# Expert phase: GpSimd gather and scatter issue unrolled, offsets taken straight from the routing tables, and the ScalarE block loop unrolled to match

A Trainium2 kernel in raw Bass, reviewed for correctness before it was run.

## The reference

~~~python
import numpy as np
import jax
import jax.numpy as jnp
def _softmax(x, axis=-1):
    return jax.nn.softmax(x, axis=axis)
def _gelu(x):
    return jax.nn.gelu(x, approximate=True)
def _silu(x):
    return jax.nn.silu(x)
def _sigmoid(x):
    return jax.nn.sigmoid(x)
def _layernorm(x, axis=-1, eps=1e-05):
    m = jnp.mean(x, axis=axis, keepdims=True)
    v = jnp.var(x, axis=axis, keepdims=True)
    return (x - m) / jnp.sqrt(v + eps)
def _scatter_add(tgt, idx, src, axis=0):
    return tgt.at[idx].add(src)
def _segment_sum(src, seg, n):
    return jax.ops.segment_sum(src, seg, n)
kernel_name = 'mk_metaformer_d1_conv_nhwc1024_r4_d81d26'
def setup_inputs(seed: int=0):
    np.random.seed(seed)
    _w = jnp.asarray
    def _rec_inputs():
        import jax
        import jax.numpy as jnp
        _gk = jax.random.key(seed)
        x = -0.000125 + 0.9999 * jax.random.normal(jax.random.fold_in(_gk, 1), (1, 64, 32, 256), jnp.float32)
        return x
    x = _rec_inputs()
    def _L0_conv_setup():
        import jax, jax.numpy as jnp
        import numpy as np
        H = 8
        EPS = 1e-05
        def _ln(x, g, b):
            m = jnp.mean(x, axis=-1, keepdims=True)
            v = jnp.mean((x - m) ** 2, axis=-1, keepdims=True)
            return (x - m) * jax.lax.rsqrt(v + EPS) * g + b
        key = jax.random.key(seed)
        B, d_m, n, L, p_d = (1, 64, 32, 256, 32)
        ks = jax.random.split(key, 12)
        s = 0.02
        return {'msa': jax.random.normal(ks[0], (B, d_m, n, L), jnp.float32), 'pairs': jax.random.normal(ks[1], (B, n, n, p_d), jnp.float32), 'ln_m_g': jnp.ones((d_m,), jnp.float32), 'ln_m_b': jnp.zeros((d_m,), jnp.float32), 'ln_p_g': jnp.ones((p_d,), jnp.float32), 'ln_p_b': jnp.zeros((p_d,), jnp.float32), 'Wq': jax.random.normal(ks[2], (d_m, d_m), jnp.float32) * s, 'Wk': jax.random.normal(ks[3], (d_m, d_m), jnp.float32) * s, 'Wv': jax.random.normal(ks[4], (d_m, d_m), jnp.float32) * s, 'Wg': jax.random.normal(ks[5], (d_m, d_m), jnp.float32) * s, 'bg': jnp.zeros((d_m,), jnp.float32), 'Wb': jax.random.normal(ks[6], (p_d, H), jnp.float32) * s, 'Wo': jax.random.normal(ks[7], (d_m, d_m), jnp.float32) * s, 'bo': jnp.zeros((d_m,), jnp.float32)}
    _L0_conv_all = _L0_conv_setup()
    _L0_conv_in = {k: v for k, v in _L0_conv_all.items() if k in ('pairs', 'ln_m_g', 'ln_m_b', 'ln_p_g', 'ln_p_b', 'Wq', 'Wk', 'Wv', 'Wg', 'bg', 'Wb', 'Wo', 'bo')}
    del _L0_conv_all
    def _L0_ffn_setup():
        import jax, jax.numpy as jnp
        import numpy as np
        TOP_K = 2
        key = jax.random.key(seed)
        ks = jax.random.split(key, 8)
        B, S, D, I, E = (4, 512, 256, 512, 8)
        scale = 0.02
        return {'hidden_states': jax.random.normal(ks[0], (B, S, D), dtype=jnp.float32), 'router_w': jax.random.normal(ks[1], (D, E), dtype=jnp.float32) * scale, 'router_b': jnp.zeros((E,), dtype=jnp.float32), 'gate_w': jax.random.normal(ks[2], (E, D, I), dtype=jnp.float32) * scale, 'gate_b': jnp.zeros((E, I), dtype=jnp.float32), 'up_w': jax.random.normal(ks[3], (E, D, I), dtype=jnp.float32) * scale, 'up_b': jnp.zeros((E, I), dtype=jnp.float32), 'down_w': jax.random.normal(ks[4], (E, I, D), dtype=jnp.float32) * scale, 'down_b': jnp.zeros((E, D), dtype=jnp.float32)}
    _L0_ffn_all = _L0_ffn_setup()
    _L0_ffn_in = {k: v for k, v in _L0_ffn_all.items() if k in ('router_w', 'router_b', 'gate_w', 'gate_b', 'up_w', 'up_b', 'down_w', 'down_b')}
    del _L0_ffn_all
    return {'x': x, 'L0_conv_pairs': _L0_conv_in['pairs'], 'L0_conv_ln_m_g': _L0_conv_in['ln_m_g'], 'L0_conv_ln_m_b': _L0_conv_in['ln_m_b'], 'L0_conv_ln_p_g': _L0_conv_in['ln_p_g'], 'L0_conv_ln_p_b': _L0_conv_in['ln_p_b'], 'L0_conv_Wq': _L0_conv_in['Wq'], 'L0_conv_Wk': _L0_conv_in['Wk'], 'L0_conv_Wv': _L0_conv_in['Wv'], 'L0_conv_Wg': _L0_conv_in['Wg'], 'L0_conv_bg': _L0_conv_in['bg'], 'L0_conv_Wb': _L0_conv_in['Wb'], 'L0_conv_Wo': _L0_conv_in['Wo'], 'L0_conv_bo': _L0_conv_in['bo'], 'L0_ffn_router_w': _L0_ffn_in['router_w'], 'L0_ffn_router_b': _L0_ffn_in['router_b'], 'L0_ffn_gate_w': _L0_ffn_in['gate_w'], 'L0_ffn_gate_b': _L0_ffn_in['gate_b'], 'L0_ffn_up_w': _L0_ffn_in['up_w'], 'L0_ffn_up_b': _L0_ffn_in['up_b'], 'L0_ffn_down_w': _L0_ffn_in['down_w'], 'L0_ffn_down_b': _L0_ffn_in['down_b']}
def reference(x, L0_conv_pairs, L0_conv_ln_m_g, L0_conv_ln_m_b, L0_conv_ln_p_g, L0_conv_ln_p_b, L0_conv_Wq, L0_conv_Wk, L0_conv_Wv, L0_conv_Wg, L0_conv_bg, L0_conv_Wb, L0_conv_Wo, L0_conv_bo, L0_ffn_router_w, L0_ffn_router_b, L0_ffn_gate_w, L0_ffn_gate_b, L0_ffn_up_w, L0_ffn_up_b, L0_ffn_down_w, L0_ffn_down_b):
    import jax
    import jax.numpy as jnp
    def _L0_conv_ref(msa, pairs, ln_m_g, ln_m_b, ln_p_g, ln_p_b, Wq, Wk, Wv, Wg, bg, Wb, Wo, bo):
        import jax, jax.numpy as jnp
        import numpy as np
        H = 8
        EPS = 1e-05
        def _ln(x, g, b):
            m = jnp.mean(x, axis=-1, keepdims=True)
            v = jnp.mean((x - m) ** 2, axis=-1, keepdims=True)
            return (x - m) * jax.lax.rsqrt(v + EPS) * g + b
        B, d_m, n, L = msa.shape
        dh = d_m // H
        sqrt_c = jnp.sqrt(jnp.asarray(dh, msa.dtype))
        x = _ln(jnp.transpose(msa, (0, 3, 2, 1)), ln_m_g, ln_m_b)
        p = _ln(pairs, ln_p_g, ln_p_b)
        bias = jnp.transpose(jnp.einsum('bijc,ch->bijh', p, Wb), (0, 3, 1, 2))[:, None]
        def heads(y):
            return jnp.transpose(y.reshape(B, L, n, H, dh), (0, 1, 3, 2, 4))
        q = heads(x @ Wq)
        k = heads(x @ Wk)
        v = heads(x @ Wv)
        g = jax.nn.sigmoid(heads(x @ Wg + bg))
        scores = jnp.einsum('blhnd,blhmd->blhnm', q, k) / sqrt_c + bias
        w = jax.nn.softmax(scores, axis=-1)
        attn = g * jnp.einsum('blhnm,blhmd->blhnd', w, v)
        attn = jnp.transpose(attn, (0, 1, 3, 2, 4)).reshape(B, L, n, d_m)
        out = attn @ Wo + bo
        return jnp.transpose(out, (0, 3, 2, 1))
    def _L0_ffn_ref(hidden_states, router_w, router_b, gate_w, gate_b, up_w, up_b, down_w, down_b):
        import jax, jax.numpy as jnp
        import numpy as np
        TOP_K = 2
        B, S, D = hidden_states.shape
        E = router_w.shape[1]
        x = hidden_states.reshape(-1, D)
        T = x.shape[0]
        logits = x @ router_w + router_b
        probs = jax.nn.softmax(logits, axis=-1)
        top_v, top_i = jax.lax.top_k(probs, TOP_K)
        top_v = top_v / jnp.sum(top_v, axis=-1, keepdims=True)
        weights = jnp.zeros((T, E), dtype=x.dtype).at[jnp.arange(T)[:, None], top_i].set(top_v)
        gate = jnp.einsum('td,edi->eti', x, gate_w) + gate_b[:, None, :]
        up = jnp.einsum('td,edi->eti', x, up_w) + up_b[:, None, :]
        h = jax.nn.silu(gate) * up
        expert_out = jnp.einsum('eti,eid->etd', h, down_w) + down_b[:, None, :]
        y = jnp.einsum('te,etd->td', weights, expert_out)
        return y.reshape(B, S, D)
    def _gn(v, G=32, eps=1e-05):
        B_, H_, W_, C_ = v.shape
        g = v.reshape(B_, H_, W_, G, C_ // G)
        m = jnp.mean(g, axis=(1, 2, 4), keepdims=True)
        s = jnp.var(g, axis=(1, 2, 4), keepdims=True)
        return ((g - m) / jnp.sqrt(s + eps)).reshape(v.shape)
    def _ln_c(v, eps=1e-06):
        m = jnp.mean(v, axis=-1, keepdims=True)
        s = jnp.var(v, axis=-1, keepdims=True)
        return (v - m) / jnp.sqrt(s + eps)
    def _ln_t(v, eps=1e-05):
        m = jnp.mean(v, axis=-1, keepdims=True)
        s = jnp.var(v, axis=-1, keepdims=True)
        return (v - m) / jnp.sqrt(s + eps)
    def _to_tokens(v):
        B_, H_, W_, C_ = v.shape
        return v.reshape(B_, H_ * W_, C_)
    def _from_tokens(t, like):
        return t.reshape(like.shape)
    x = x + _L0_conv_ref(_ln_c(x), L0_conv_pairs, L0_conv_ln_m_g, L0_conv_ln_m_b, L0_conv_ln_p_g, L0_conv_ln_p_b, L0_conv_Wq, L0_conv_Wk, L0_conv_Wv, L0_conv_Wg, L0_conv_bg, L0_conv_Wb, L0_conv_Wo, L0_conv_bo)
    t = _to_tokens(x)
    t = t + _L0_ffn_ref(_ln_t(t), L0_ffn_router_w, L0_ffn_router_b, L0_ffn_gate_w, L0_ffn_gate_b, L0_ffn_up_w, L0_ffn_up_b, L0_ffn_down_w, L0_ffn_down_b)
    x = _from_tokens(t, x)
    return x
_drawn_inputs = setup_inputs
def setup_inputs(seed=0):
    import zlib
    import numpy as np
    out = dict(_drawn_inputs(seed))
    spreads = {'L0_conv_ln_m_g': (1.0, 0.6),
     'L0_conv_ln_m_b': (0.0, 0.8),
     'L0_conv_ln_p_g': (1.0, 0.6),
     'L0_conv_ln_p_b': (0.0, 0.8),
     'L0_conv_bg': (0.0, 0.8),
     'L0_conv_bo': (0.0, 0.1),
     'L0_ffn_router_b': (0.0, 0.1),
     'L0_ffn_gate_b': (0.0, 0.8),
     'L0_ffn_up_b': (0.0, 0.8),
     'L0_ffn_down_b': (0.0, 0.1)}
    factors = {'L0_conv_pairs': 8.0,
     'L0_conv_Wq': 8.0,
     'L0_conv_Wk': 8.0,
     'L0_conv_Wv': 8.0,
     'L0_conv_Wg': 8.0,
     'L0_conv_Wb': 8.0,
     'L0_conv_Wo': 8.0,
     'L0_ffn_gate_w': 3.21,
     'L0_ffn_up_w': 3.181,
     'L0_ffn_down_w': 3.036}
    for name, (base, spread) in spreads.items():
        noise = np.random.default_rng([zlib.crc32(name.encode()), seed]).standard_normal(out[name].shape)
        drawn = base * np.exp(spread * noise) if base else spread * noise
        out[name] = jnp.asarray(drawn.astype(out[name].dtype))
    for name, factor in factors.items():
        out[name] = (out[name] * factor).astype(out[name].dtype)
    return out
~~~

## The kernel before

This version passed the check below.

Parts that the change does not touch are left out, as marked.

~~~python
import concourse.bass as bass
from concourse import mybir
from contextlib import ExitStack
D_MODEL = 64
N_SEQ = 32
L_COL = 256
HEADS = 8
D_HEAD = D_MODEL // HEADS
P_DIM = 32
EXPERTS = 8
FF = 512
P = 128
N_HALF = N_SEQ // 2
QUADS = N_HALF // 4
L_HALF = L_COL // 2
GROUP = 4
CHUNK = 16
PAIR = 2 * CHUNK
PAIRS = L_COL // PAIR
TOK = CHUNK * N_SEQ
VCOL = GROUP * D_HEAD + GROUP
Q_SCALE = float(D_HEAD) ** -0.5
TOKENS = D_MODEL * N_SEQ
TILES = TOKENS // P
TOP_K = 2
SLOTS = P
BLOCKS = (TOKENS * TOP_K + EXPERTS * (SLOTS - 1)) // SLOTS
BODY = (BLOCKS - 3) // 4
W_EXP = 2 * 2 * FF + (FF // P) * L_COL
W_PIECE = W_EXP // 3
ASSIGN = TILES * TOP_K
PIECES = 4
PIECE = ASSIGN // PIECES
EPS_COL = 1e-6
EPS_TOK = 1e-5
def build(nc, x, pairs, ln_m_g, ln_m_b, ln_p_g, ln_p_b, Wq, Wk, Wv, Wg, bg, Wb, Wo, bo,
          router_w, router_b, gate_w, gate_b, up_w, up_b, down_w, down_b, out):
    fp32, fp16, i32 = mybir.dt.float32, mybir.dt.float16, mybir.dt.int32
    ALU, ACT, AX = mybir.AluOpType, mybir.ActivationFunctionType, mybir.AxisListType
    ctx = ExitStack()
    with ctx:
        def sb(name, shape, dt=fp32):
            return ctx.enter_context(nc.sbuf_tensor(name, shape, dt))
        def sem(name):
            return ctx.enter_context(nc.semaphore(name))
# ... lines 46 to 73 left out
        head_mask = sb("head_mask", [P, GROUP])
        small = sb("small", [P, 218])
        small_i = sb("small_i", [P, 2], i32)
        maxes = sb("maxes", [P, 4, CHUNK])
# ... lines 78 to 81 left out
        bank = [ctx.enter_context(nc.psum_tensor(f"bank{i}", [P, 512], fp32)) for i in range(8)]
# ... lines 83 to 105 left out
        bn2 = g_pre[:, 128:320].rearrange("p (n s) -> p n s", s=12)
        mv = small[:, 0:32].rearrange("p (n s) -> p n s", s=2)
        neg_mean = g_pre[:, 96:112]
        g_col, b_col, bo_col, qb_col, kb_col = (small[:, 144 + i:145 + i] for i in range(5))
        v_tile = [v_exp[:, i, :].rearrange("p (s g l c) -> p s g l c", s=2, g=2, c=VCOL) for i in range(2)]
        gate_v = [gate[:, i, :].rearrange("p (s q c) -> p s q c", s=2, q=4) for i in range(2)]
        N_TABLES = 11
        N_PAR, N_CENTER, N_ONES, N_PREP = 17, 5, 2 * 2 * (1 + GROUP), 3 + 2 + GROUP + 5
        var_col, sd_col, rs_col, tmp_col = (small[:, 32 + 16 * i:48 + 16 * i] for i in range(4))
        sum_tok, var_tok, sd_tok = (small[:, 96 + 16 * i:112 + 16 * i] for i in range(3))
        rs_tok, tmp_tok = (small[:, 160 + 16 * i:176 + 16 * i] for i in range(2))
        rw_sb = small[:, 192:208].rearrange("p (c e) -> p c e", c=2)
        rb_row = small[:, 208:216]
        spare_row = small[:, 216:217]
        minus_mean = att[:].rearrange("p q c v -> p (q c v)")[:, 0:P]
        wo_half = g_pre[:, 128:192]
# ... lines 122 to 132 left out
        ws_flat = w_stage[:].rearrange("p k w -> p (k w)")
        def two(flat, at, size, dt=None, parts=None):
            out2 = []
            for i in range(2):
# ... lines 137 to 139 left out
            return out2
        xg = two(ws_flat, 0, L_COL)
        x_hi = two(ws_flat, 512, P, fp16, 2)
        x_lo = two(ws_flat, 768, P, fp16, 2)
        y_sum = two(ws_flat, 1024, L_COL)
        yw = two(ws_flat, 1536, L_COL)
        h_sb = two(ws_flat, 2048, FF)
        g_sum = two(ve_flat, 0, FF)
# ... lines 148 to 151 left out
        r_place = se_flat.bitcast(fp16).rearrange("p (a t) -> p a t", a=ASSIGN)
        r_values = ve_flat[:, 0:ASSIGN * 3 * BLOCKS // 2].bitcast(fp16).rearrange("p (a t) -> p a t", a=ASSIGN)
        r_block = ve_flat[:, 1872:1872 + ASSIGN * BLOCKS // 2].bitcast(fp16).rearrange("p (a t) -> p a t", a=ASSIGN)
        r_iota128 = att_t[:, 0:128].bitcast(i32)
        iota_f = att_t[:, 128:256]
        r_thr = att_t[:, 256:272].bitcast(i32)
        thr_f = att_t[:, 272:288]
        r_tid = att_t[:, 288:304].bitcast(i32)
        tid_f = att_t[:, 304:320]
        r_rev = att_t[:, 320:328].bitcast(i32)
        rev_f = att_t[:, 328:336]
        an_flat = att_n[:].rearrange("p c v -> p (c v)")
        at_flat = att[:].rearrange("p q c v -> p (q c v)")
        r_logit = an_flat[:, 0:128].rearrange("p (n e) -> p n e", n=TILES)
        r_top = an_flat[:, 128:384].rearrange("p (k n e) -> p k n e", k=TOP_K, n=TILES)
        r_mark = an_flat[:, 384:512].rearrange("p (n e) -> p n e", n=TILES)
        r_sel = at_flat[:, 0:64].bitcast(fp16)
        r_incl = at_flat[:, 64:128].bitcast(fp16)
        r_keep, r_slot = at_flat[:, 128:256], at_flat[:, 256:384]
        r_rest = at_flat[:, 384:512].rearrange("p (n e) -> p n e", n=TILES)
        r_tmp = proj[:, 0:256].rearrange("p (k n e) -> p k n e", k=TOP_K, n=TILES)
        r_slots, r_w = proj[:, 256:288], proj[:, 288:320]
        r_m1, r_m2, r_first, r_exp, r_den = (proj[:, 320 + 16 * i:336 + 16 * i] for i in range(5))
        r_p, r_b = (proj[:, 400 + 32 * i:432 + 32 * i] for i in range(2))
        r_one8, r_nb = proj[:, 496:504], proj[:, 504:512]
        r_cum, r_base = g_pre[:, 480:488], g_pre[:, 488:496]
        rw_pad = maxes[:].rearrange("p a l -> p (a l)").rearrange("p (c e) -> p c e", c=2)
        logit_t = ve_flat[:, 0:TOK]
        r_cmp = k_hi[:].bitcast(fp32)[:, 0:128].rearrange("p (e k) -> p e k", e=EXPERTS)
        r_ints = q_hi[:].bitcast(i32)
        r_wh, r_wl = q_lo[:, 0:ASSIGN], q_lo[:, ASSIGN:2 * ASSIGN]
        r_ecmp = g_pre[:, 0:BLOCKS * EXPERTS].rearrange("p (b e) -> p b e", b=BLOCKS)
        r_tab = k_lo[:].bitcast(fp32)
        g_idx = [r_ints[:, 128 + i:129 + i] for i in range(2)]
        s_idx = [r_ints[:, 130 + i:131 + i] for i in range(2)]
        ga_flat = gate[:].rearrange("p a b -> p (a b)")
        t_gather, t_scatter, t_expert = (ga_flat[:, 64 * i:64 * i + BLOCKS].bitcast(i32) for i in range(3))
        t_weight = ga_flat[:, 192:192 + BLOCKS]
        def steps(eng, signal):
            count = [0]
            def step(ins):
                ins.then_inc(signal, 1)
                count[0] += 1
                eng.wait_ge(signal, count[0])
                return count[0]
            return step
        names = """
            const_p const_v dve_step x_in0 x_in1 x_in2 x_in3 par_in pairs_in pair_par_in r_in
            w_in0 w_in1 w_in2 w_prep ones_ready wide_ready pair_v pool_pair root_in root_out table_loaded
            stats_ready mean_ready negm_ready xcol_dve xcol_act cen_ready sq_ready
            ztok_ready zhi_ready zlo_ready zlo_last ztr_ready zst0 zst1 zst_last
            pe_prep pe_bias vec_copied bias_copied
            zpair_ready q_ps k_ps g_ps v_ps s_ps av_ps at_ps wo_ps
            qf_ready qh_ready kf_ready kh_ready q_lo_ready k_lo_ready qexp_hi_ready qexp_lo_ready
            max_ready sub_ready exp_ready et_ready vt_ready rden_ready norm_ready vb_ready
            gpre_ready gate_ready att_ready att_hi_ready att_lo_ready att_t_ready x1_ready w_hi_done w_lo_done
            rw_ready rt_ps rt_sb logit_ps lt_ready lt_ps rs_ready xn_act xn_pool rows_out x1_out
            route_p sel_ready route_ps shift_ready prob_ready den_ready wfirst_ready w_ready
            block_ready values_pool place_ready tab_ps tables_ready bias_rows up_rows zero_ready pad_out
            gcol_ready scol_ready x_got0 x_got1 xt_ps xh_ready xl_ready gu_ps gadd_ready silu_ready uadd_ready
            h_ready ht_ps hh_ready hl_ready y_ps yadd_ready y_ready y_scattered""".split()
        s = {n: sem(n) for n in names}
        token_rows = nc.dram_tensor("token_rows", (TOKENS, L_COL), fp32, kind="Internal").ap()
        block = ctx.enter_context(nc.Block())
        x_view = x[0].rearrange("d (h n) l -> h d n l", h=2)
        @block.sync
        def _(sp):
            for q in range(QUADS):
                for h in range(2):
                    sp.dma_start(x_rows[64 * h:64 * h + 64, 4 * q:4 * q + 4, :],
                                 x_view[h, :, 4 * q:4 * q + 4, :]).then_inc(s[f"x_in{q}"], 16)
            for h in range(2):
                rows = slice(64 * h, 64 * h + 64)
                for k, w in enumerate((Wq, Wk, Wv, Wg)):
                    sp.dma_start(w_raw[rows, 64 * k:64 * k + 64], w).then_inc(s["par_in"], 16)
                for col, v in ((g_col, ln_m_g), (b_col, ln_m_b), (bo_col, bo)):
                    sp.dma_start(col[rows, :], v.rearrange("(d a) -> d a", a=1)).then_inc(s["par_in"], 16)
                sp.dma_start(wo_half[rows, :], Wo).then_inc(s["par_in"], 16)
            sp.dma_start(bg_row, bg.partition_broadcast(P)).then_inc(s["par_in"], 16)
            sp.dma_start(rw_sb, router_w.rearrange("(c p) e -> p c e", p=P)).then_inc(s["r_in"], 16)
            sp.dma_start(rb_row, router_b.partition_broadcast(P)).then_inc(s["r_in"], 16)
            for e in range(EXPERTS):
                parts = (gate_w[e].rearrange("(c p) i -> p c i", p=P), up_w[e].rearrange("(c p) i -> p c i", p=P),
                         down_w[e].rearrange("(c p) l -> p c l", p=P))
                for k in range(3):
                    if e >= 1:
                        sp.wait_ge(s["w_hi_done"], 3 * (e - 1) + k + 1)
                        sp.wait_ge(s["w_lo_done"], 3 * (e - 1) + k + 1)
                    c = 2 if k < 2 else 4
                    sp.dma_start(w_stage[:, k, :].rearrange("p (c i) -> p c i", c=c),
# ... lines 242 to 251 left out
            sp.dma_start(down_b_all, down_b.rearrange("e l -> (e l)").partition_broadcast(P)).then_inc(s["bias_rows"], 16)
            r_view = token_rows.rearrange("(d h n) l -> h d n l", h=2, n=N_HALF)
            for part in range(2):
                if part == 0:
# ... lines 256 to 268 left out
            for part in range(2):
                if part == 1:
                    sp.wait_ge(s["x_got0"], 16)
                half = slice(EXPERTS * FF // 2 * part, EXPERTS * FF // 2 * (part + 1))
                sp.dma_start(up_b_all[:, half], up_rows[half].partition_broadcast(P)).then_inc(s["up_rows"], 16)
            sp.wait_ge(s["x1_out"], 64)
            sp.wait_ge(s["pad_out"], 16)
            sp.wait_ge(s["y_scattered"], 16 * BLOCKS)
        @block.gpsimd
        def _(pool):
# ... lines 279 to 303 left out
            def prepare_weights():
                pool.wait_ge(s["par_in"], 16 * N_PAR)
                prep(pool.tensor_scalar(w_fold[:, 0:128], w_raw[:, 0:128], g_col, None, ALU.mult))
                prep(pool.tensor_scalar(w_fold[:, 384:448], w_raw[:, 192:256], g_col, None, ALU.mult))
                for h in range(GROUP):
                    c0 = (GROUP * D_HEAD + D_HEAD) * h
                    prep(pool.tensor_scalar(
                        w_fold[:, 128:384].rearrange("p (g r) -> p g r", g=2)[:, :, c0:c0 + D_HEAD],
                        w_raw[:, 128:192].rearrange("p (g r) -> p g r", g=2)[:, :, 8 * h:8 * h + 8],
                        g_col, None, ALU.mult))
            def split_weights():
                prep(pool.tensor_tensor(w_lo[0:64, :], w_fold[0:64, :], w_hi[0:64, :], ALU.subtract))
                prep(pool.tensor_scalar(wo_half, wo_half, 0.5, None, ALU.mult))
                prep(pool.tensor_copy(wo_parts[:, 0, :], wo_half))
                prep(pool.tensor_tensor(wo_parts[0:64, 1, :], wo_half[0:64, :], wo_parts[0:64, 0, :], ALU.subtract))
# ... lines 319 to 340 left out
            def weights_low(e, pieces):
                for k in pieces:
                    pool.wait_ge(s["w_hi_done"], 3 * e + k + 1)
                    hi = w_exp[:, bass.ds(e * 2 * W_EXP + k * W_PIECE, W_PIECE)]
                    lo = w_exp[:, bass.ds(e * 2 * W_EXP + W_EXP + k * W_PIECE, W_PIECE)]
                    pool.tensor_tensor(lo, w_stage[:, k, :], hi, ALU.subtract).then_inc(s["w_lo_done"], 1)
            def pool_step(j, first=False, last=False):
# ... lines 348 to 368 left out
            pool_step(1)
            with pool.Fori(0, PAIRS // 2 - 2) as i:
                pool_step(2 * i + 2)
                pool_step(2 * i + 3)
# ... lines 373 to 392 left out
            table(pool.iota(r_rev, pattern=[[-1, EXPERTS]], base=EXPERTS, channel_multiplier=0))
            table(pool.memset(r_keep, 1.0))
            table(pool.memset(r_keep.rearrange("p (e n) -> p e n", e=EXPERTS)[:, :, 0:1], 0.0))
            table(pool.memset(r_one8, 1.0))
            assert n_r[0] == N_TABLES
            pool.wait_ge(s["rs_ready"], 1)
            for n in range(TILES - 4, TILES):
                pool.tensor_scalar(xn[:, n, :], x_rows[:, n, :], mv[:, n, 0:1], rs_col[:, n:n + 1],
                                   ALU.subtract, ALU.mult).then_inc(s["xn_pool"], 1)
            pool.wait_ge(s["prob_ready"], 1)
            pool.tensor_scalar(r_den, r_exp, 1.0, None, ALU.add).then_inc(s["den_ready"], 1)
            weight = steps(pool, s["w_ready"])
            pool.wait_ge(s["wfirst_ready"], 1)
            weight(pool.tensor_tensor(r_w[:, TILES:2 * TILES], r_exp, r_w[:, 0:TILES], ALU.mult))
            weight(pool.tensor_copy(r_wh, r_w))
            weight(pool.tensor_tensor(r_wl, r_w, r_wh, ALU.subtract))
            pool.wait_ge(s["block_ready"], 1)
            for piece in range(PIECES):
                if piece == PIECES // 2:
                    pool.tensor_tensor(r_values[:, TILES:, 0:BLOCKS], r_block[:, TILES:, :],
                                       tid_f.unsqueeze(2).broadcast_to([P, TILES, BLOCKS]), ALU.mult)                        .then_inc(s["values_pool"], 1)
                cols = slice(PIECE * piece, PIECE * (piece + 1))
                for part, w in ((1, r_wh), (2, r_wl)):
                    pool.tensor_tensor(r_values[:, cols, BLOCKS * part:BLOCKS * (part + 1)], r_block[:, cols, :],
                                       w[:, cols].unsqueeze(2).broadcast_to([P, PIECE, BLOCKS]), ALU.mult)\
                        .then_inc(s["values_pool"], 1)
            pool.wait_ge(s["tables_ready"], 1)
            pool.wait_ge(s["rows_out"], 64)
            pool.wait_ge(s["x1_out"], 64)
            pool.wait_ge(s["pad_out"], 16)
            hold, one_word = [small[0:1, 152 + i:153 + i] for i in range(4)], t_weight[0:1, 0:1]
            def gather(turn, par, first=False):
                b = 2 * turn + par
                if not first:
                    pool.wait_ge(s["xt_ps"], b - 1)
                    pool.wait_ge(s[f"x_got{par}"], 16 * turn)
                    pool.wait_ge(s["gcol_ready"], b)
                    pool.tensor_tensor(hold[0], one_word, one_word, ALU.mult)
                pool.tensor_copy(g_idx[par], t_gather[:, bass.ds(b, 1)]).then_inc(s["gcol_ready"], 1)
                pool.wait_ge(s["gcol_ready"], b + 1)
                pool.tensor_tensor(hold[1], one_word, one_word, ALU.mult)
                pool.indirect_dma_start(xg[par], None, token_rows, bass.IndirectOffsetOnAxis(g_idx[par], 0))\
                    .then_inc(s[f"x_got{par}"], 16)
            def scatter(b, par, first=False):
                if not first:
                    pool.wait_ge(s["y_scattered"], 16 * b)
                    pool.wait_ge(s["scol_ready"], b)
                    pool.tensor_tensor(hold[2], one_word, one_word, ALU.mult)
                pool.tensor_copy(s_idx[par], t_scatter[:, bass.ds(b, 1)]).then_inc(s["scol_ready"], 1)
                pool.wait_ge(s["scol_ready"], b + 1)
                pool.wait_ge(s["y_ready"], b + 1)
                pool.tensor_tensor(hold[3], one_word, one_word, ALU.mult)
                pool.indirect_dma_start(out, bass.IndirectOffsetOnAxis(s_idx[par], 0), yw[par], None,
                                        compute_op=ALU.add).then_inc(s["y_scattered"], 16)
            gather(0, 0, first=True)
            gather(0, 1, first=True)
            gather(1, 0)
            gather(1, 1)
            scatter(0, 0, first=True)
            with pool.Fori(0, 2 * BODY - 1) as i:
                gather(i + 2, 0)
                scatter(2 * i + 1, 1)
                gather(i + 2, 1)
                scatter(2 * i + 2, 0)
            gather(2 * BODY + 1, 0)
            for b in range(4 * BODY - 1, BLOCKS):
                scatter(b, b % 2)
        @block.tensor
        def _(pe):
            def keep_warm(count, free_bank=bank[7]):
                for _ in range(count):
                    pe.matmul(free_bank[:], ident_h[:], ones_h[:].unsqueeze(1).broadcast_to([P, 4, P]),
                              start=True, stop=True)
            def fold_vectors():
                pe.wait_ge(s["wide_ready"], 1)
                for h in range(2):
                    for k in range(2):
                        pe.matmul(bank[7][64 * h:64 * h + 64, k:k + 1], w_raw[0:64, 64 * k:64 * k + 64],
                                  b_col[0:64, :], start=True, stop=True)
                pe.wait_ge(s["r_in"], 32)
                for c in range(2):
                    pe.matmul(bank[7][:, 8:16], minus_mean, rw_sb[:, c, :], start=(c == 0), stop=(c == 1))
                pe.matmul(bank[7][:, 128:256], b_wide, w_raw[0:64, 128:256], start=True, stop=True)\
                    .then_inc(s["pe_prep"], 1)
            def pair_bias():
                pe.wait_ge(s["pair_v"], 3)
                out_v = bank[2][0:32, 0:HEADS * N_SEQ].rearrange("p (h i) -> p h i", i=N_SEQ)
                for i in range(N_SEQ):
                    mm = pe.matmul(out_v[:, :, i], pr[2][:, i, :], wb_sb, start=True, stop=True)
                mm.then_inc(s["pe_bias"], 1)
            def centre(q):
                if q == 1:
                    pe.wait_ge(s["xcol_act"], 4)
                else:
                    pe.wait_ge(s["xcol_dve"], 4 * max(q, 1))
                if q == 0:
                    pe.wait_ge(s["const_v"], N_CENTER)
# ... lines 490 to 524 left out
            SC = [[bank[0], bank[1]], [bank[2], bank[3]]]
            PJ = [bank[4], bank[5]]
            MS = bank[7]
# ... lines 528 to 644 left out
            pe_step(1, 1, second=True)
            with pe.Fori(0, PAIRS // 2 - 2) as i:
                pe_step(2 * i + 2, 0)
                pe_step(2 * i + 3, 1)
# ... lines 649 to 719 left out
            GU = [[bank[0], bank[1]], [bank[2], bank[3]]]
            XT, HT, YB = bank[4], bank[5], bank[6]
# ... lines 722 to 724 left out
            def weights_of(par):
                return pe.snap(expert_reg[par], min_val=0, max_val=EXPERTS - 1) * (2 * W_EXP)
            def tokens_in(turn, par, first=False):
                b = 2 * turn + par
                pe.wait_ge(s[f"x_got{par}"], 16 * (turn + 1))
                if not first:
                    pe.wait_ge(s["xl_ready"], b)
                for c in range(2):
                    mm = pe.transpose(XT[:, P * c:P * c + P], xg[par][:, P * c:P * c + P], ident[:])
                mm.then_inc(s["xt_ps"], 1)
            def hidden(b, par, k, e, first=False):
                if k == 0:
                    pe.wait_ge(s["xl_ready"], b + 1)
                if not first:
                    pe.wait_ge(s["gadd_ready"] if k == 0 else s["uadd_ready"], b - 1)
                n = 0
                for xs, w in ((x_hi, 0), (x_hi, 1), (x_lo, 0)):
                    for c in range(2):
# ... lines 743 to 745 left out
                        n += 1
                mm.then_inc(s["gu_ps"], 1)
            def hidden_turned(b, par, first=False):
                pe.wait_ge(s["h_ready"], b + 1)
# ... lines 750 to 754 left out
            def down(b, par, e, first=False):
# ... lines 756 to 759 left out
                for c in range(4):
                    for hs, w in ((h_hi, 0), (h_lo, 0), (h_hi, 1)):
                        mm = pe.matmul(YB[:, 0:L_COL], hs[par][:, c, :],
                                       w_exp[:, w * W_EXP + 2 * W_PIECE + c * L_COL:][:, bass.ds(e, L_COL)],
                                       start=(n == 0), stop=(n == 11))
                        n += 1
                mm.then_inc(s["y_ps"], 1)
            def pe_block(turn, par, first=False, more=2):
                b = 2 * turn + par
                if more >= 1:
                    e1 = weights_of(1 - par)
# ... lines 771 to 775 left out
                if more >= 2:
                    load_expert(b + 2, par)
                    tokens_in(turn + 1, par)
                down(b, par, e0, first=first)
            pe.wait_ge(s["tables_ready"], 1)
# ... lines 781 to 788 left out
            pe_block(0, 0, first=True)
            with pe.Fori(0, BODY) as i:
                pe_block(2 * i, 1)
                pe_block(2 * i + 1, 0)
                pe_block(2 * i + 1, 1)
                pe_block(2 * i + 2, 0)
            pe_block(2 * BODY, 1, more=1)
            pe_block(2 * BODY + 1, 0, more=0)
        @block.scalar
        def _(act):
# ... lines 799 to 872 left out
            def weights_high(e, k):
                act.wait_ge(s[f"w_in{k}"], 16 * (e + 1))
                act.activation(w_exp[:, bass.ds(e * 2 * W_EXP + k * W_PIECE, W_PIECE)], w_stage[:, k, :],
                               ACT.Copy).then_inc(s["w_hi_done"], 1)
            def turned_out(j, last=False):
# ... lines 878 to 908 left out
            act_step(1, 1, second=True)
            with act.Fori(0, PAIRS // 2 - 2) as i:
                act_step(2 * i + 2, 0)
                act_step(2 * i + 3, 1)
# ... lines 913 to 928 left out
            tokens_out(1, 0)
            tokens_out(1, 1)
            tokens_out(1, 2)
            tokens_out(1, 3)
            root(6, sd_col, var_col)
            act.wait_ge(s["logit_ps"], 1)
            act.activation(logit_t, bank[4][:], ACT.Copy).then_inc(s["lt_ready"], 1)
            act.wait_ge(s["rs_ready"], 1)
            for n in range(TILES - 4):
                normalised(n)
            act.wait_ge(s["shift_ready"], 1)
            act.activation(r_exp, r_exp, ACT.Exp).then_inc(s["prob_ready"], 1)
            act.activation(sd_tok[:, 1:2], sd_tok[:, 0:1], ACT.Silu).then_inc(s["table_loaded"], 1)
            def tokens_high(b, par, first=False):
                act.wait_ge(s["xt_ps"], b + 1)
                if not first:
                    act.wait_ge(s["gu_ps"], 2 * (b - 1))
                act.activation(x_hi[par], bank[4][:, 0:L_COL].rearrange("p (c t) -> p c t", c=2),
                               ACT.Copy).then_inc(s["xh_ready"], 1)
            def silu(b, par, first=False):
                act.wait_ge(s["gadd_ready"], b + 1)
                if not first:
                    act.wait_ge(s["h_ready"], b - 1)
                act.activation(g_silu[par], g_sum[par], ACT.Silu).then_inc(s["silu_ready"], 1)
            def hidden_high(b, par, first=False):
                act.wait_ge(s["ht_ps"], b + 1)
                act.activation(h_hi[par], bank[5][:].rearrange("p (c t) -> p c t", c=4),
                               ACT.Copy).then_inc(s["hh_ready"], 1)
            def weigh(b, par, first=False):
                act.wait_ge(s["yadd_ready"], b + 1)
                if not first:
                    act.wait_ge(s["scol_ready"], b)
                act.activation(yw[par], y_sum[par], ACT.Copy, scale=t_weight[:, bass.ds(b, 1)])\
                    .then_inc(s["y_ready"], 1)
            def act_block(b, par, first=False, more=2):
                hidden_high(b, par, first=first)
                if more >= 1:
                    silu(b + 1, 1 - par, first=first)
                if more >= 2:
                    tokens_high(b + 2, par)
                weigh(b, par, first=first)
            tokens_high(0, 0, first=True)
            tokens_high(1, 1, first=True)
            silu(0, 0, first=True)
            act_block(0, 0, first=True)
            with act.Fori(0, BODY) as i:
                for k in range(4):
                    act_block(4 * i + k + 1, (k + 1) % 2)
            act_block(BLOCKS - 2, 1, more=1)
            act_block(BLOCKS - 1, 0, more=0)
        @block.vector
        def _(dve):
            step = steps(dve, s["dve_step"])
            n_v = [0]
            def const(ins):
                ins.then_inc(s["const_v"], 1)
                n_v[0] += 1
            def rsqrt(k, y, v, sd, t, ready):
                dve.wait_ge(s["root_out"], k + 1)
                step(dve.reciprocal(y, sd))
                step(dve.tensor_tensor(t, v, y, ALU.mult))
                step(dve.tensor_tensor(t, t, y, ALU.mult))
                step(dve.tensor_scalar(t, t, -0.5, 1.5, ALU.mult, ALU.add))
                last = dve.tensor_tensor(y, y, t, ALU.mult)
                if ready:
                    last.then_inc(ready, 1)
                else:
                    step(last)
            const(dve.memset(ones_h[:], 1.0))
            step(dve.memset(minus_mean, -1.0 / L_COL))
            const(dve.memset(center, 0.0))
            dve.wait_ge(s["const_v"], 2)
            for h in range(2):
                const(dve.memset(center[64 * h:64 * h + 64, 64 * h:64 * h + 64], -1.0 / D_MODEL))
            dve.wait_ge(s["const_v"], 4)
            dve.wait_ge(s["const_p"], 9)
            const(dve.tensor_tensor(center, center, ident[:], ALU.add))
            assert n_v[0] == N_CENTER
            step(dve.tensor_scalar(small_i[:, 1:2], small_i[:, 0:1], 3, 3, ALU.logical_shift_right, ALU.bitwise_and))
            step(dve.tensor_copy(small[:, 150:151], small_i[:, 1:2]))
            for h in range(GROUP):
                step(dve.tensor_scalar(head_mask[:, h:h + 1], small[:, 150:151], float(h), None, ALU.is_equal))
            dve.wait_ge(s["pairs_in"], 16)
            step(dve.tensor_reduce(pair_s[:, 0:32], pr[0], AX.X, ALU.add))
            dve.tensor_scalar(pair_s[:, 0:32], pair_s[:, 0:32], 1.0 / P_DIM, None, ALU.mult).then_inc(s["pair_v"], 1)
            def statistics(rows, done):
                for n in rows:
# ... lines 1016 to 1030 left out
            dve.wait_ge(s["mean_ready"], N_HALF)
            dve.tensor_scalar(var_col, mv[:, :, 1], EPS_COL, None, ALU.add).then_inc(s["root_in"], 1)
            dve.wait_ge(s["root_in"], 2)
            rsqrt(1, rs_col, var_col, sd_col, tmp_col, None)
            dve.scalar_tensor_tensor(out=neg_mean, in0=mv[:, :, 0], scalar=-1.0, in1=rs_col, op0=ALU.mult,
                                     op1=ALU.mult).then_inc(s["negm_ready"], 1)
# ... lines 1037 to 1044 left out
            for q in range(QUADS):
# ... lines 1046 to 1051 left out
                dve.wait_ge(s["root_in"], q + 3)
                rsqrt(q + 2, rs_tok, var_tok, sd_tok, tmp_tok, None)
                for h in range(2):
                    if q >= 1:
# ... lines 1056 to 1066 left out
                if q == 3:
                    dve.wait_ge(s["pe_prep"], 1)
                    step(dve.tensor_scalar(qb_col, bank[7][:, 0:1], Q_SCALE, None, ALU.mult))
                    step(dve.tensor_copy(kb_col, bank[7][:, 1:2]))
                    step(dve.tensor_copy(v_row[:], bank[7][:, 128:192]))
# ... lines 1072 to 1088 left out
            def pair_tokens(j, first=False):
                if not first:
                    dve.wait_ge(s["v_ps"], 4 * j)
                src = z_stack[:].rearrange("p l n -> p (l n)")[:, bass.ds(j * (PAIR * N_SEQ), PAIR * N_SEQ)]
                dve.tensor_copy(z_pair[:].bitcast(fp32), src.bitcast(fp32)).then_inc(s["zpair_ready"], 1)
            def soften(j, c, first=False):
# ... lines 1095 to 1101 left out
                for g in range(2):
                    dve.wait_ge(s["max_ready"], 4 * j + 2 * c + g + 1)
                    dve.tensor_tensor(s_exp[:, c, g, :].rearrange("p (l m) -> p l m", l=CHUNK),
                                      bank[2 * c + g][:].rearrange("p (l m) -> p l m", l=CHUNK),
                                      maxes[:, 2 * c + g, :].unsqueeze(2).broadcast_to([P, CHUNK, N_SEQ]),
                                      ALU.subtract).then_inc(s["sub_ready"], 1)
            def turn(j, c, first=False):
                dve.wait_ge(s["exp_ready"], 2 * j + c + 1)
                if not first:
# ... lines 1111 to 1147 left out
            def spread_queries(j, first=False):
                if first:
                    dve.wait_ge(s["qh_ready"], 1)
                    for h in range(GROUP):
                        dve.tensor_scalar(q_exp[:, 0, :, h, :], q_hi[:].rearrange("p (l n) -> p l n", l=CHUNK),
                                          head_mask[:, h:h + 1], None, ALU.mult).then_inc(s["qexp_hi_ready"], 1)
                dve.wait_ge(s["q_lo_ready"], j + 1)
                if not first:
                    dve.wait_ge(s["s_ps"], 2 * j)
                for h in range(GROUP):
                    dve.tensor_scalar(q_exp[:, 1, :, h, :], q_lo[:].rearrange("p (l n) -> p l n", l=CHUNK),
                                      head_mask[:, h:h + 1], None, ALU.mult).then_inc(s["qexp_lo_ready"], 1)
            def add_rows(j):
                dve.wait_ge(s["wo_ps"], j + 1)
                for c in range(2):
                    dst = x_rows[:, :, bass.ds(PAIR * j + CHUNK * c, CHUNK)]
                    dve.scalar_tensor_tensor(
                        out=dst, in0=bank[7][:, 256 * c:256 * c + 256].rearrange("p (l n) -> p n l", l=CHUNK),
                        scalar=bo_col, in1=dst, op0=ALU.add, op1=ALU.add).then_inc(s["x1_ready"], 1)
            def dve_step(j, par, first=False, second=False, last=False):
# ... lines 1168 to 1176 left out
                if not first and not second:
                    add_rows(j - 2)
                turn(j, 0, first=first)
                if not last:
                    values_turned(j + 1, 0, 0, 1 - par, early=first)
# ... lines 1182 to 1232 left out
            dve.wait_ge(s["mean_ready"], 2 * TILES)
            dve.tensor_scalar(var_col, mv[:, :, 1], EPS_TOK, None, ALU.add).then_inc(s["root_in"], 1)
            dve.wait_ge(s["root_in"], 7)
            dve.wait_ge(s["route_p"], N_TABLES)
# ... lines 1237 to 1313 left out
            def tokens_low(b, par, first=False):
                dve.wait_ge(s["xh_ready"], b + 1)
                dve.tensor_tensor(x_lo[par], bank[4][:, 0:L_COL].rearrange("p (c t) -> p c t", c=2), x_hi[par],
                                  ALU.subtract).then_inc(s["xl_ready"], 1)
            def expert_of(b):
                return dve.value_load(t_expert[0:1, bass.ds(b, 1)], min_val=0, max_val=EXPERTS - 1)
            def gate_bias(b, par, e, first=False):
                dve.wait_ge(s["gu_ps"], 2 * b + 1)
                if not first:
                    dve.wait_ge(s["silu_ready"], b - 1)
                dve.tensor_tensor(g_sum[par], bank[2 * par][:], gate_b_all[:, bass.ds(e * FF, FF)], ALU.add)\
                    .then_inc(s["gadd_ready"], 1)
            def up_bias(b, par, e, first=False):
                dve.wait_ge(s["gu_ps"], 2 * b + 2)
                dve.tensor_tensor(u_sum[par], bank[2 * par + 1][:], up_b_all[:, bass.ds(e * FF, FF)], ALU.add)\
                    .then_inc(s["uadd_ready"], 1)
            def gated(b, par, first=False):
                dve.wait_ge(s["silu_ready"], b + 1)
                dve.wait_ge(s["uadd_ready"], b + 1)
                if not first:
                    dve.wait_ge(s["ht_ps"], b - 1)
# ... lines 1335 to 1369 left out
_INS = ['x', 'L0_conv_pairs', 'L0_conv_ln_m_g', 'L0_conv_ln_m_b', 'L0_conv_ln_p_g', 'L0_conv_ln_p_b', 'L0_conv_Wq',
# ... lines 1371 to 1373 left out
def kernel(**inputs):
# ... lines 1375 to 1380 left out
    for name in _INS:
        a = _np.ascontiguousarray(inputs[name])
        arrays[f"in_{name}_dram"] = a
        args.append(nc.dram_tensor(f"in_{name}_dram", a.shape, _mybir.dt.from_np(a.dtype), kind="ExternalInput").ap())
    args.append(nc.dram_tensor("out_dram", (TOKENS + SLOTS, L_COL), _mybir.dt.float32, kind="ExternalOutput").ap())
# ... lines 1386 to 1389 left out
~~~

## The change

The change removes work from the GpSimd stream of the expert phase. Each indirect DMA used to copy its index column into a small staging column, wait on that copy, and run a dummy one-word multiply before issuing. With all 39 blocks unrolled in Python, the offset can be the static slices `t_gather[:, b:b + 1]` and `t_scatter[:, b:b + 1]`, so the copies, the holds and the semaphores `gcol_ready` and `scol_ready` go away. ScalarE's `weigh` now protects the `yw` double buffer by waiting on `y_scattered` directly, and its block loop is unrolled so that the block number is a plain integer.

~~~diff
--- before.py
+++ after.py
@@ -181,10 +181,8 @@
         r_ints = q_hi[:].bitcast(i32)
         r_wh, r_wl = q_lo[:, 0:ASSIGN], q_lo[:, ASSIGN:2 * ASSIGN]
         r_ecmp = g_pre[:, 0:BLOCKS * EXPERTS].rearrange("p (b e) -> p b e", b=BLOCKS)
         r_tab = k_lo[:].bitcast(fp32)
-        g_idx = [r_ints[:, 128 + i:129 + i] for i in range(2)]
-        s_idx = [r_ints[:, 130 + i:131 + i] for i in range(2)]
         ga_flat = gate[:].rearrange("p a b -> p (a b)")
         t_gather, t_scatter, t_expert = (ga_flat[:, 64 * i:64 * i + BLOCKS].bitcast(i32) for i in range(3))
         t_weight = ga_flat[:, 192:192 + BLOCKS]
         def steps(eng, signal):
@@ -207,9 +205,9 @@
             gpre_ready gate_ready att_ready att_hi_ready att_lo_ready att_t_ready x1_ready w_hi_done w_lo_done
             rw_ready rt_ps rt_sb logit_ps lt_ready lt_ps rs_ready xn_act xn_pool rows_out x1_out
             route_p sel_ready route_ps shift_ready prob_ready den_ready wfirst_ready w_ready
             block_ready values_pool place_ready tab_ps tables_ready bias_rows up_rows zero_ready pad_out
-            gcol_ready scol_ready x_got0 x_got1 xt_ps xh_ready xl_ready gu_ps gadd_ready silu_ready uadd_ready
+            x_got0 x_got1 xt_ps xh_ready xl_ready gu_ps gadd_ready silu_ready uadd_ready
             h_ready ht_ps hh_ready hl_ready y_ps yadd_ready y_ready y_scattered""".split()
         s = {n: sem(n) for n in names}
         token_rows = nc.dram_tensor("token_rows", (TOKENS, L_COL), fp32, kind="Internal").ap()
         block = ctx.enter_context(nc.Block())
@@ -419,45 +417,26 @@
             pool.wait_ge(s["tables_ready"], 1)
             pool.wait_ge(s["rows_out"], 64)
             pool.wait_ge(s["x1_out"], 64)
             pool.wait_ge(s["pad_out"], 16)
-            hold, one_word = [small[0:1, 152 + i:153 + i] for i in range(4)], t_weight[0:1, 0:1]
-            def gather(turn, par, first=False):
-                b = 2 * turn + par
-                if not first:
+            def gather(b):
+                if b >= 2:
                     pool.wait_ge(s["xt_ps"], b - 1)
-                    pool.wait_ge(s[f"x_got{par}"], 16 * turn)
-                    pool.wait_ge(s["gcol_ready"], b)
-                    pool.tensor_tensor(hold[0], one_word, one_word, ALU.mult)
-                pool.tensor_copy(g_idx[par], t_gather[:, bass.ds(b, 1)]).then_inc(s["gcol_ready"], 1)
-                pool.wait_ge(s["gcol_ready"], b + 1)
-                pool.tensor_tensor(hold[1], one_word, one_word, ALU.mult)
-                pool.indirect_dma_start(xg[par], None, token_rows, bass.IndirectOffsetOnAxis(g_idx[par], 0))\
-                    .then_inc(s[f"x_got{par}"], 16)
-            def scatter(b, par, first=False):
-                if not first:
+                pool.indirect_dma_start(xg[b % 2], None, token_rows,
+                                        bass.IndirectOffsetOnAxis(t_gather[:, b:b + 1], 0))\
+                    .then_inc(s[f"x_got{b % 2}"], 16)
+            def scatter(b):
+                if b >= 1:
                     pool.wait_ge(s["y_scattered"], 16 * b)
-                    pool.wait_ge(s["scol_ready"], b)
-                    pool.tensor_tensor(hold[2], one_word, one_word, ALU.mult)
-                pool.tensor_copy(s_idx[par], t_scatter[:, bass.ds(b, 1)]).then_inc(s["scol_ready"], 1)
-                pool.wait_ge(s["scol_ready"], b + 1)
                 pool.wait_ge(s["y_ready"], b + 1)
-                pool.tensor_tensor(hold[3], one_word, one_word, ALU.mult)
-                pool.indirect_dma_start(out, bass.IndirectOffsetOnAxis(s_idx[par], 0), yw[par], None,
+                pool.indirect_dma_start(out, bass.IndirectOffsetOnAxis(t_scatter[:, b:b + 1], 0), yw[b % 2], None,
                                         compute_op=ALU.add).then_inc(s["y_scattered"], 16)
-            gather(0, 0, first=True)
-            gather(0, 1, first=True)
-            gather(1, 0)
-            gather(1, 1)
-            scatter(0, 0, first=True)
-            with pool.Fori(0, 2 * BODY - 1) as i:
-                gather(i + 2, 0)
-                scatter(2 * i + 1, 1)
-                gather(i + 2, 1)
-                scatter(2 * i + 2, 0)
-            gather(2 * BODY + 1, 0)
-            for b in range(4 * BODY - 1, BLOCKS):
-                scatter(b, b % 2)
+            gather(0)
+            gather(1)
+            for b in range(BLOCKS):
+                if b + 2 < BLOCKS:
+                    gather(b + 2)
+                scatter(b)
         @block.tensor
         def _(pe):
             def keep_warm(count, free_bank=bank[7]):
                 for _ in range(count):
@@ -955,10 +934,10 @@
                 act.activation(h_hi[par], bank[5][:].rearrange("p (c t) -> p c t", c=4),
                                ACT.Copy).then_inc(s["hh_ready"], 1)
             def weigh(b, par, first=False):
                 act.wait_ge(s["yadd_ready"], b + 1)
-                if not first:
-                    act.wait_ge(s["scol_ready"], b)
+                if b >= 2:
+                    act.wait_ge(s["y_scattered"], 16 * (b - 1))
                 act.activation(yw[par], y_sum[par], ACT.Copy, scale=t_weight[:, bass.ds(b, 1)])\
                     .then_inc(s["y_ready"], 1)
             def act_block(b, par, first=False, more=2):
                 hidden_high(b, par, first=first)
@@ -970,11 +949,10 @@
             tokens_high(0, 0, first=True)
             tokens_high(1, 1, first=True)
             silu(0, 0, first=True)
             act_block(0, 0, first=True)
-            with act.Fori(0, BODY) as i:
-                for k in range(4):
-                    act_block(4 * i + k + 1, (k + 1) % 2)
+            for b in range(1, BLOCKS - 2):
+                act_block(b, b % 2)
             act_block(BLOCKS - 2, 1, more=1)
             act_block(BLOCKS - 1, 0, more=0)
         @block.vector
         def _(dve):
~~~

## The check

The check is the build for the chip, then a run in the instruction-level simulator with its race detector on. The run must end, and the outputs must be finite and agree with the reference within bounds. The ways it can end:

A. it passes
B. a data race: two accesses to the same memory (SBUF, PSUM or DRAM) that nothing orders, a PSUM bank conflict among them
C. a semaphore race: a wait that different increments can meet, or an increment or clear that is not ordered with a wait and can change what the wait sees
D. deadlock or hang: instructions wait on each other for ever, whether the build finds the cycle, the simulator stops, or the run times out
E. NaN or inf turns up in an output or on the way
F. wrong values: finite, but they differ from the reference by more than the check allows
G. a read of memory that was never written or still holds another tile's data, or an access out of bounds
H. the build refuses the kernel: no space, an operand or instruction that the hardware rules do not allow, or a check of the builder such as low-precision accumulation
I. the chip stops the program with an error

## The review, before the run

Sizes: BLOCKS = (4096 + 8·127)//128 = 39 and BODY = 9. The blocks are 0, then 1..36, then 37 and 38.

**`yw` reuse, the main rewritten ordering.** `weigh(b)` writes `yw[b % 2]`, and the scatter of block b-2 is its earlier reader. The new guard is `act.wait_ge(s["y_scattered"], 16 * (b - 1))`, which means scatters 0..b-2 have fully landed. `scatter(b)` waits for `16 * b` before issuing, so only one scatter is ever in flight. A multiple of 16 on `y_scattered` can therefore only mean whole scatters. Blocks 0 and 1 need no guard against a scatter. Their overlap with the old `w_stage` contents is closed by the gather → PE → DVE → `yadd_ready` chain, which already covered `weigh(0)`.

**`xg` reuse.** `gather(b)` waits for `xt_ps >= b - 1`, so block b-2 has been transposed. Those transposes waited for `x_got{par} >= 16 * (turn + 1)`. The dropped Pool wait on `x_got` is thus implied through PE: the earlier gather landed, PE read it, and PE then incremented. Two gathers never share one `x_got` semaphore in flight. The SP wait on `x_got0 >= 16` still means that gather 0 has landed.

**Index columns.** `t_gather` and `t_scatter` are written before `tables_ready`, which Pool awaits before any gather. The old code read these columns and `t_weight` through the last blocks, so nothing overwrites them during the phase. They are `bitcast(i32)` views, and the old staging copy was i32 to i32, so the values are unchanged. The staging columns were also 4-byte-aligned `[P, 1]` slices of a larger tile, so the operand form is the same.

**Removed holds.** The copy's semaphore ordered a fresh Pool write before the DMA's index read. That write no longer exists. Pool runs no engine instruction after the `values_pool` products, which must be finished before the tables can be built. The remaining waits stand before the DMA in the issuing stream. This is the least certain place, because the holds may also have met an unstated need of an indirect DMA placed directly after a wait.

**Deadlock.** The Pool order is g0 g1 | g2 s0 | g3 s1 | ... | g38 s36 | s37 s38. That is one gather less ahead than before. `pe_block(b)` runs `tokens_in` for block b+2 before `down(b)`, so gather b+2 must be issued without needing scatter b. It is issued just before scatter b and just after scatter b-1.

Scatter b-1 needs `weigh(b-1)`, hence `down(b-1)`, which precedes `pe_block(b)` on PE. On ScalarE, `tokens_high(b+1)` stands before `weigh(b-1)` and needs gather b+1, which is issued before scatter b-1. `weigh(b)` needs scatter b-2, which is issued before gather b+1. No cycle closes.

**Counts.** There are 39 gathers: 20 on `x_got0` (PE's last wait is 320) and 19 on `x_got1` (304). There are 39 scatters, giving 624, which matches SP's final `16 * BLOCKS`. ScalarE runs block 0, `range(1, 37)`, then 37 and 38. The parity `b % 2` equals the old `(k + 1) % 2`. Every `b` reaching `if b >= 2` is a Python integer.

**DRAM.** The scatter-adds remain serial. `out` is initialised before them through `x1_out` and `pad_out`, and `token_rows` through `rows_out`. Duplicate handling and the pad rows are untouched.

**PSUM and numerics.** No bank access, operand value or rounding changes. No shown line still uses the removed semaphores or index columns.

Chances: A 0.84, B 0.04, C 0.02, D 0.03, E 0.01, F 0.02, G 0.01, H 0.02, I 0.01.

Forecast: A.

## The result

The version passed the check. It also gave the right result on a Trainium2 chip.

## Which parts matter

Each of these was run through the same check:

- the change without its part at lines 185 to 186 (from `g_idx = [r_ints[:, 128 + i:129 + i] for i in range(2)]`) of the kernel before: passed the check

## Why

BLOCKS is 39, so the unrolled Pool stream issues 39 gathers and 39 scatters. PE's last waits on `x_got0` and `x_got1` are 320 and 304, which are 20 and 19 gathers. SP's last wait, `16 * BLOCKS`, is 624 and equals 39 scatters.

**`yw`.** ScalarE writes `yw[b % 2]` in `weigh(b)`, and the scatter of block b-2 reads the same half. The old guard, `scol_ready >= b`, worked indirectly: the index copy for scatter b-1 came after Pool's wait for 16·(b-1) on `y_scattered`. The new line `act.wait_ge(s["y_scattered"], 16 * (b - 1))` states that fact directly. The count is sound because `scatter(b)` waits for `16 * b` before issuing, so only one scatter is in flight.

For b up to 36 a second chain gives the same order. `tokens_high(b + 2)` stands before `weigh(b)` and needs gather b+2. Pool issues that gather after scatter b-1, and scatter b-1 waited for scatters 0..b-2. Blocks 37 and 38 have no such chain, and in the printed code only the new wait protects block 38. With `16 * (b - 2)`, `weigh(38)` would wait for scatters 0..35 while scatter 36 could still be reading that half of `yw` (not run).

**`xg`.** `pool.wait_ge(s["xt_ps"], b - 1)` means that the transposes of blocks 0..b-2 are done. Before transposing block b-2, PE waited for its gather on the same `x_got` semaphore. The removed Pool wait on `x_got` was therefore implied, and two gathers are never in flight on one `x_got`.

**Order inside the Pool loop.** `gather(b + 2)` stands before `scatter(b)`, and this matters. On ScalarE, `tokens_high(b + 2, par)` stands before `weigh(b, par, ...)`; on PE, `tokens_in` stands before `down(b, ...)`. With the two Pool calls swapped, Pool would wait at `scatter(b)` for `y_ready`, which `weigh(b)` raises. ScalarE would wait at `tokens_high(b + 2)` for a transpose whose gather stands after that scatter in Pool's stream. That would be a deadlock (not run).

**Index columns.** The old staging columns were rewritten on Pool for each block, so they needed `gcol_ready`, `scol_ready` and the waits around the copies. The static slices `t_gather[:, b:b + 1]` and `t_scatter[:, b:b + 1]` lie in tables that are not rewritten in the phase, as far as the printed code goes. Pool waits for `tables_ready` before the first gather. Both the write-then-read hazard and the reuse hazard disappear with the copies.

**ScalarE loop.** `if b >= 2` needs a Python integer. `for b in range(1, BLOCKS - 2)` covers blocks 1 to 36, as nine trips of four did, and `b % 2` gives the old parity.

**What the evidence does not settle.** The one partial run left the definitions at lines 185 to 186 in place and passed. With the rest of the change applied no printed line uses those views, so the run shows only that removing them is not needed for the pass. No run isolates the new `yw` guard, the dropped `x_got` wait or the removed hold multiplies. What the holds were needed for in the old code is not shown, and the lines that write the tables are left out.

## On a chip

This version gave the right result on a Trainium2 chip, so the pass was borne out there; the result shown does not cover other relative timings of Pool, ScalarE and the DMAs. By the Trainium skill's GPSIMD page, consecutive Pool instructions are not a barrier between the Q7 cores, and dropping the index copies leaves fewer places where a wait has to supply that order. That an indirect DMA can do without the hold multiplies rests on these passing results, not on a skill page.

## The review in hindsight

The forecast was right. The deciding step was to find, for each buffer that is still reused, a chain in the new code that replaces the removed wait: `y_scattered` for `yw`, and `xt_ps` through PE's wait on `x_got` for `xg`. The other strong step was writing out the Pool order "g0 g1 | g2 s0 | g3 s1" and setting it against ScalarE's and PE's program order, which closed the deadlock question.

The review named the removed holds as the least certain place and left 0.16 for all failures together; the passing runs show that the new code did without the holds there, without explaining what they were for.

One thing could have gone further. The review treats the new `weigh` guard as equally needed in every block from 2 on. Following gather b+2 back through scatter b-1 shows that it is implied up to block 36, and it is decisive for block 38, so the tail is where an off-by-one that weakens the wait could have shown. This does not affect the verdict.

## What to carry to other kernels

When a semaphore is removed, list every wait on it, including those on other engines, and find for each the remaining chain that gives the same order, or show that the access it ordered is gone. Check the last trips separately, because a chain through prefetched work stops when the prefetch stops. When a loop that issues DMAs is unrolled or reordered, set its issue order against the program order of each engine that consumes the data. By the Trainium skill's DMA page, a semaphore shared by two DMAs in flight can reach a count before the earlier one has fully landed, so unless the wait is for the total of all transfers on it, confirm that a single transfer is in flight before trusting multiples of 16.
